# A change to a kernel

A Trainium2 kernel in Tile for eight cores. Each change is traced through the code before it is run; then its result is given, and at the end why.

## The inputs

From the reference program:

~~~python
kernel_name = 'mk_macaron_d1_jaxref_r8_874bb7'
~~~

The reference program's inputs, by name, type and shape, before any split over the cores:

~~~text
L0_attn_x: bfloat16 [4, 512, 128]
L0_attn_attn_W: bfloat16 [128, 256]
L0_attn_attn_b: bfloat16 [256]
L0_attn_freq_W: bfloat16 [256, 64]
L0_attn_freq_b: bfloat16 [64]
L0_attn_out_W: bfloat16 [128, 128]
L0_attn_out_b: bfloat16 [128]
L0_attn_proj_W: bfloat16 [128, 128]
L0_attn_proj_b: bfloat16 [128]
L0_attn_identity: bfloat16 [128]
L0_ffn_norm_weight: bfloat16 [128]
L0_ffn_router_w: bfloat16 [8, 128]
L0_ffn_router_b: bfloat16 [8]
L0_ffn_fc1_w: bfloat16 [8, 512, 128]
L0_ffn_fc1_b: bfloat16 [8, 512]
L0_ffn_fc2_w: bfloat16 [8, 128, 512]
L0_ffn_fc2_b: bfloat16 [8, 128]
~~~

## The kernel

This version passes the check below.

~~~python
import contextlib
import math
import concourse.bass as bass
from concourse import mybir
F32 = mybir.dt.float32
BF = mybir.dt.bfloat16
F16 = mybir.dt.float16
I32 = mybir.dt.int32
I16 = mybir.dt.int16
ALU = mybir.AluOpType
ACT = mybir.ActivationFunctionType
AX = mybir.AxisListType
ALL = [list(range(8))]
PASSES = 5
NJ = 16
NT1 = 17.0
TURN = 65536.0
SCALE = TURN / (2.0 * math.pi)
MAGIC = 12582912.0
def input_shard_spec():
    e8 = ("core_a", "core_b", "hbm")
    return {
        "L0_attn_x": (("core_a", "core_b"), None, None),
        "L0_ffn_fc1_w": (e8, None, None),
        "L0_ffn_fc1_b": (e8, None),
        "L0_ffn_fc2_w": (e8, None, None),
        "L0_ffn_fc2_b": (e8, None),
    }
def kernel(tc, ins, outs):
    nc = tc.nc
    x = ins["L0_attn_x"]
    V, S, G_, P = nc.vector, nc.scalar, nc.gpsimd, nc.tensor
    ET = mybir.EngineType
    LNEXP = "natural_log_exp_and_others"
    msched = contextlib.ExitStack()
    msched.enter_context(tc.manual_schedule(engines={ET.DVE, ET.PE, ET.Activation}))
    S.preload_act_table_set(LNEXP)
    with tc.sbuf_pool(name="sb", bufs=1) as sb:
        def T(name, shape, dt=F32):
            return sb.tile(shape, dt, name=name)
        def bcast(dst, src, pattern, stream, kind="repeat"):
            with tc.collective(replica_groups=ALL, shared_outs=[dst], sems=1, stream=stream) as cc:
                (recv,) = cc.sems
                inc = cc.remote_dma_broadcast_einops(dst, src, remote_sem=recv, **{kind: pattern})
                cc.wait_inc(recv, inc, acquire=[dst])
        def col(ap):
            return ap.rearrange("(p o) -> p o", o=1)
        ones = T("ones", [128, 128], BF)
        V.memset(ones[:], 1.0)
        vpid = V.partition_id()
        par = V.snap(vpid % 2)
        xa = T("xa", [128, 4, 128], BF)
        nc.sync.dma_start(out=xa[:], in_=x[0].rearrange("(p r) c -> p r c", r=4))
        wr8 = T("wr8", [8, 128], BF)
        S.dma_start(out=wr8[:], in_=ins["L0_ffn_router_w"][:, :])
        nw8 = T("nw8", [8, 128], BF)
        nc.sync.dma_start(out=nw8[:], in_=ins["L0_ffn_norm_weight"][:].partition_broadcast(8))
        nw = T("nw", [128, 1], BF)
        nc.sync.dma_start(out=nw[:], in_=col(ins["L0_ffn_norm_weight"][:]))
        f1w = T("f1w", [128, 4, 128], BF)
        S.dma_start(out=f1w[:], in_=ins["L0_ffn_fc1_w"][0].rearrange("(p k) h -> p k h", k=4))
        rb = T("rb", [128, 8], BF)
        nc.sync.dma_start(out=rb[:], in_=ins["L0_ffn_router_b"][:].partition_broadcast(128))
        f2w = T("f2w", [128, 512], BF)
        S.dma_start(out=f2w[:], in_=ins["L0_ffn_fc2_w"][0])
        aw = T("aw", [128, 256], BF)
        nc.sync.dma_start(out=aw[:], in_=ins["L0_attn_attn_W"][:, :])
        ow = T("ow", [128, 128], BF)
        nc.sync.dma_start(out=ow[:], in_=ins["L0_attn_out_W"][:, :])
        wf = T("wf", [128, 2, 64], BF)
        nc.sync.dma_start(out=wf[:], in_=ins["L0_attn_freq_W"][:, :].rearrange("(t c) f -> c t f", t=2))
        f1b = T("f1b", [128, 4], BF)
        nc.sync.dma_start(out=f1b[:], in_=ins["L0_ffn_fc1_b"][0].rearrange("(p k) -> p k", k=4))
        bq = T("bq", [128, 1], BF)
        nc.sync.dma_start(out=bq[:], in_=col(ins["L0_attn_attn_b"][0:128]))
        obc = T("obc", [128, 1], BF)
        nc.sync.dma_start(out=obc[:], in_=col(ins["L0_attn_out_b"][:]))
        idc = T("idc", [128, 1], BF)
        nc.sync.dma_start(out=idc[:], in_=col(ins["L0_attn_identity"][:]))
        fbr = T("fbr", [128, 64], BF)
        nc.sync.dma_start(out=fbr[:], in_=ins["L0_attn_freq_b"][:].partition_broadcast(128))
        f2b = T("f2b", [128, 128], BF)
        nc.sync.dma_start(out=f2b[:], in_=ins["L0_ffn_fc2_b"][0].partition_broadcast(128))
        bv = T("bv", [128, 128], BF)
        nc.sync.dma_start(out=bv[:], in_=ins["L0_attn_attn_b"][128:256].partition_broadcast(128))
        obr = T("obr", [128, 128], BF)
        nc.sync.dma_start(out=obr[:], in_=ins["L0_attn_out_b"][:].partition_broadcast(128))
        pw = T("pw", [128, 128], BF)
        nc.sync.dma_start(out=pw[:], in_=ins["L0_attn_proj_W"][:, :])
        pbr = T("pbr", [128, 128], BF)
        nc.sync.dma_start(out=pbr[:], in_=ins["L0_attn_proj_b"][:].partition_broadcast(128))
        idb = T("idb", [128, 128], BF)
        G_.memset(idb[:], 0.0)
        G_.affine_select(out=idb[:], in_=idb[:], compare_op=ALU.not_equal, fill=1.0,
                         base=0, pattern=[[-1, 128]], channel_multiplier=1)
        id8 = T("id8", [8, 8])
        cen = T("cen", [128, 128], BF)
        nwf = T("nwf", [128, 1])
        f1bf = T("f1bf", [128, 4])
        eps10 = T("eps10", [128, 1])
        eps5 = T("eps5", [128, 1])
        on1 = ones[:]
        row1 = ones[0:1, :]
        wn8 = T("wn8", [8, 128])
        wsum = T("wsum", [8, 2])
        wc8 = T("wc8", [8, 128])
        class Banks:
            def __init__(self, name):
                self.pool = tc.psum_pool(name=name, bufs=1, reuse_waits="tile")
                self.ps = self.pool.__enter__()
            def r(self):
                return self.ps.tile([128, 512], F32, name="r", bufs=2)
            def tr(self, n=128):
                return self.r()[:, 0:n // 2].bitcast(BF)
            def one(self, name):
                return self.ps.tile([128, 512], F32, name=name)
            def close(self):
                self.pool.__exit__(None, None, None)
        B = Banks("psm")
        wrT = T("wrT", [128, 8])
        x0b = T("x0b", [128, 2, 128], BF)
        def stats(tag, xin, mul, eps):
            st = T("st" + tag, [128, 2, 6])
            mv = T("mv" + tag, [128, 2, 2])
            bs = T("bs" + tag, [128, 2])
            rs = T("rs" + tag, [128, 2])
            for t in range(2):
                V.bn_stats(out=st[:, t, :], in_=xin[t])
            for t in range(2):
                V.bn_aggr(out=mv[:, t, :], in_=st[:, t, :])
            S.activation(out=bs[:], in_=mv[:, :, 1], func=ACT.Ln, scale=mul, bias=eps[:, 0:1])
            S.activation(out=rs[:], in_=bs[:], func=ACT.Exp, scale=-0.5)
            return mv, rs
        def front(tag, xin, mv, rs, xt, lbank, tbank, early):
            pk = T("pk" + tag, [128, 16])
            src = lbank[:, 0:16].rearrange("p (t e) -> p t e", t=2)
            xn = T("xn" + tag, [128, 2, 128], BF)
            xall = [T("xall%d" % t + tag, [128, 8, 128], BF) for t in range(2)]
            xTb = [T("xTb%d" % t + tag, [128, 128], BF) for t in range(2)]
            pxn = [None, None]
            def norm(t):
                V.tensor_scalar(out=xn[:, t, :], in0=xin[t], scalar1=mv[:, t, 0:1],
                                scalar2=rs[:, t:t + 1], op0=ALU.subtract, op1=ALU.mult)
            def turn(t):
                pxn[t] = tbank(t)
                return P.transpose(pxn[t], xn[:, t, :], idb[:])
            def send(t):
                V.tensor_copy(xTb[t][:], pxn[t])
                bcast(xall[t][:], xTb[t][:], "R p f -> S p R f", "x%d" % t)
            def logits():
                for t in range(2):
                    l = P.matmul(src[:, t, :], lhsT=xt[t], rhs=wrT[:], start=True, stop=True)
                return l
            lg = T("lg" + tag, [128, 2, 8])
            nmx = T("nmx" + tag, [128, 2])
            ex = T("ex" + tag, [128, 2, 8])
            sm = T("sm" + tag, [128, 2])
            rsm = T("rsm" + tag, [128, 2])
            p = T("p" + tag, [128, 8, 2])
            if early:
                norm(0)
                turn(0)
                norm(1)
                turn(1)
                S.activation(out=e18[:], in_=q18[:], func=ACT.Exp)
                V.tensor_copy(wrT[:], pr)
                V.tensor_copy(nwf[:], nw[:])
                send(0)
                send(1)
                f1trans()
                lastp = logits()
                f2p = f2trans()
                V.tensor_scalar(out=cen[:], in0=idb[:], scalar1=-1.0 / 128, scalar2=None, op0=ALU.add)
            else:
                logits()
            for t in range(2):
                V.scalar_tensor_tensor(out=lg[:, t, :], in0=src[:, t, :], scalar=rs[:, t:t + 1], in1=rb[:],
                                       op0=ALU.mult, op1=ALU.add)
            V.tensor_reduce(out=nmx[:], in_=lg[:], axis=AX.X, op=ALU.max, negate=True)
            if early:
                V.tensor_copy(f2T[:].rearrange("p k f -> p (k f)"), f2p)
            else:
                norm(0)
                norm(1)
                turn(0)
                lastp = turn(1)
            for t in range(2):
                laste = S.activation(out=ex[:, t, :], in_=lg[:, t, :], func=ACT.Exp, bias=nmx[:, t:t + 1])
            V.tensor_reduce(out=sm[:], in_=ex[:], axis=AX.X, op=ALU.add)
            if not early:
                send(0)
            V.reciprocal(out=rsm[:], in_=sm[:])
            lastv = V.tensor_tensor(out=p[:].rearrange("p e t -> p t e"), in0=ex[:],
                                    in1=rsm[:].unsqueeze(2).to_broadcast([128, 2, 8]), op=ALU.mult)
            bcast(pk[:].rearrange("p (r t) -> p r t", t=2), p[:], "R p S t -> S p R t", "z", "rearrange")
            if not early:
                send(1)
            return p, pk, xall, ex, (lastv, laste, lastp)
        x0s = [x0b[:, t, :] for t in range(2)]
        xtA = T("xtA", [128, 256])
        f1T = T("f1T", [128, 4, 128], BF)
        f2T = T("f2T", [128, 4, 128], BF)
        w3 = T("w3", [128, 384], BF)
        wqm = T("wqm", [128, 256], BF)
        wqf, wmf, wvc = wqm[:, 0:128], wqm[:, 128:256], w3[:, 256:384]
        bqf = T("bqf", [128, 128])
        bru = T("bru", [128, 128], BF)
        idr = T("idr", [128, 128], BF)
        win = T("win", [128, 256], BF)
        wf2 = wf[:].rearrange("c t f -> c (t f)")
        i18 = T("i18", [128, 18])
        jp1 = i18[:, 1:17]
        q18 = T("q18", [128, 18])
        r18 = T("r18", [128, 18])
        e18 = T("e18", [128, 18])
        d17 = T("d17", [128, 17])
        dw = T("dw", [128, 16])
        def search(tag, pk, fill):
            pc = B.one("pc")[:, 0:64]
            thr, lo, w, base = e18[:, 1:17], None, None, None
            for it in range(PASSES):
                def tl(name, n=1):
                    return T("%s%d" % (name, it) + tag, [128, n])
                mk = T("mk%d" % (it % 2) + tag, [128, 16, NJ], BF)
                V.tensor_tensor(out=mk[:], in0=pk[:].unsqueeze(2).to_broadcast([128, 16, NJ]),
                                in1=thr.unsqueeze(1).to_broadcast([128, 16, NJ]), op=ALU.is_ge)
                for g in range(4):
                    P.matmul(pc, lhsT=on1, rhs=mk[:, 4 * g:4 * g + 4, :], start=(g == 0), stop=(g == 3))
                if 0 < it < PASSES - 1:
                    wq, base = tl("wq"), tl("base", NJ)
                    V.tensor_scalar(out=wq[:], in0=w[:], scalar1=1.0 / NT1, scalar2=None, op0=ALU.mult)
                    V.scalar_tensor_tensor(out=base[:], in0=jp1, scalar=wq[:, 0:1], in1=lo[:].to_broadcast([128, NJ]),
                                           op0=ALU.mult, op1=ALU.add)
                fill(it)
                cn = tl("cn", NJ)
                V.tensor_reduce(out=cn[:], in_=pc.rearrange("p (i j) -> p j i", i=4), axis=AX.X, op=ALU.add)
                jk, nlo = tl("jk", NJ), tl("lo")
                if it == 0:
                    jk2, nw = tl("jk2", NJ), tl("w")
                    V.scalar_tensor_tensor(out=jk[:], in0=cn[:], scalar=256.0, in1=dw[:],
                                           op0=ALU.is_ge, op1=ALU.mult, accum_out=nw[:])
                    V.scalar_tensor_tensor(out=jk2[:], in0=cn[:], scalar=256.0, in1=d17[:, 0:16],
                                           op0=ALU.is_ge, op1=ALU.mult, accum_out=nlo[:])
                    nthr = tl("thr", NJ)
                    V.scalar_tensor_tensor(out=nthr[:], in0=jp1, scalar=nw[:, 0:1], in1=nlo[:].to_broadcast([128, NJ]),
                                           op0=ALU.mult, op1=ALU.add)
                    w = nw
                else:
                    n = tl("n")
                    V.tensor_scalar(out=jk[:], in0=cn[:], scalar1=256.0, scalar2=None, op0=ALU.is_ge,
                                    op1=ALU.add, accum_out=n[:])
                    if it < PASSES - 1:
                        nthr = tl("thr", NJ)
                        V.scalar_tensor_tensor(out=nthr[:], in0=w[:].to_broadcast([128, NJ]), scalar=n[:, 0:1],
                                               in1=base[:], op0=ALU.mult, op1=ALU.add)
                    V.scalar_tensor_tensor(out=nlo[:], in0=n[:], scalar=w[:, 0:1], in1=lo[:],
                                           op0=ALU.mult, op1=ALU.add)
                    if it < PASSES - 1:
                        w = wq
                lo, thr = nlo, nthr[:]
                yield
            gk = T("gk" + tag, [128, 16], BF)
            V.scalar_tensor_tensor(out=gk[:], in0=pk[:], scalar=lo[:, 0:1], in1=pk[:], op0=ALU.is_ge, op1=ALU.mult)
            gr = T("gr" + tag, [128, 8, 2], BF)
            bcast(gr[:], gk[:].rearrange("p (r t) -> p r t", t=2), "R p S t -> S p R t", "g", "rearrange")
            gkf = T("gkf" + tag, [128, 16])
            V.tensor_copy(gkf[:], gk[:])
            yield gkf, gr
        def ffn(tag, xall, pk, fill):
            hTs = [T("hT%d" % t + tag, [128, 4, 1024], BF) for t in range(2)]
            pys = {}
            def fc1(n):
                t, k = n // 4, n % 4
                ph = B.ps.tile([128, 1024], F32, name="ph", bufs=2)
                for hf in range(2):
                    P.matmul(ph[:, hf * 512:(hf + 1) * 512], lhsT=f1T[:, k, :],
                             rhs=xall[t][:, hf * 4:(hf + 1) * 4, :], start=True, stop=True)
                return S.activation(out=hTs[t][:, k, :], in_=ph[:], func=ACT.Gelu, bias=f1bf[:, k:k + 1])
            def fc2(t, ks):
                gs = (1, 0)
                if ks[0] == 0:
                    if t == 1:
                        ph = B.ps.tile([128, 1024], F32, name="ph", bufs=2)
                    for g in gs:
                        b = B.r()[:] if t == 0 else ph[:, g * 512:(g + 1) * 512]
                        pys[t, g] = b.rearrange("p (r f) -> p r f", r=4)
                        P.matmul(pys[t, g], lhsT=row1, rhs=f2b[0:1].unsqueeze(1).to_broadcast([1, 4, 128]),
                                 start=True, stop=False)
                for k in ks:
                    for g in gs:
                        for i in range(4):
                            r = 4 * g + i
                            P.matmul(pys[t, g][:, i, :], lhsT=hTs[t][:, k, r * 128:(r + 1) * 128], rhs=f2T[:, k, :],
                                     start=False, stop=(k == 3 and i == 3))
            yes = [T("ye%d" % t + tag, [128, 8, 128], BF) for t in range(2)]
            yr = [T("yr%d" % t + tag, [128, 8, 128], BF) for t in range(2)]
            def gated(t, g, eng):
                gv = gkf[:].rearrange("p (r t) -> p r t", t=2)[:, 4 * g:4 * g + 4, t]
                if eng is V:
                    V.tensor_tensor(out=yes[t][:, 4 * g:4 * g + 4, :], in0=pys[t, g],
                                    in1=gv.unsqueeze(2).to_broadcast([128, 4, 128]), op=ALU.mult)
                else:
                    for i in range(4):
                        S.activation(out=yes[t][:, 4 * g + i, :], in_=pys[t, g][:, i, :], func=ACT.Copy,
                                     scale=gv[:, i:i + 1])
            def send(t):
                bcast(yr[t][:], yes[t][:], "R p S f -> S p R f", "y%d" % t, "rearrange")
            sr = search(tag, pk, fill)
            fc1(0)
            fc1(1)
            next(sr)
            fc1(2)
            next(sr)
            fc1(3)
            fc2(0, (0,))
            fc1(4)
            next(sr)
            fc2(0, (1,))
            fc1(5)
            fc2(0, (2,))
            next(sr)
            fc1(6)
            fc2(0, (3,))
            last = fc1(7)
            next(sr)
            fc2(1, (0, 1, 2))
            gkf, gr = next(sr)
            fc2(1, (3,))
            gated(0, 1, V)
            gated(0, 0, V)
            send(0)
            gsum = T("gsum" + tag, [128, 2])
            g2 = T("g2" + tag, [128, 2])
            rg = T("rg" + tag, [128, 2])
            V.tensor_reduce(out=gsum[:], in_=gr[:].rearrange("p e t -> p t e"), axis=AX.X, op=ALU.add)
            V.tensor_scalar(out=g2[:], in0=gsum[:], scalar1=1e-9, scalar2=2.0, op0=ALU.max, op1=ALU.mult)
            V.reciprocal(out=rg[:], in_=g2[:])
            gated(1, 1, S)
            gated(1, 0, V)
            send(1)
            fill(PASSES)
            warm(24, B.one("pw"))
            return yr, rg
        def combine(t, yr, po):
            for e in range(8):
                P.matmul(po, lhsT=idb[:], rhs=yr[t][:, e, :], start=(e == 0), stop=(e == 7))
        def residual(out, po, rg, t, xin):
            V.scalar_tensor_tensor(out=out, in0=po, scalar=rg[:, t:t + 1], in1=xin, op0=ALU.mult, op1=ALU.add)
        def warm(n, bank):
            for _ in range(n):
                P.matmul(bank[:, 0:128], lhsT=on1, rhs=on1, start=True, stop=True)
        wb = B.ps.tile([128, 1024], F32, name="ph", bufs=2)
        warm(21, wb)
        V.memset(eps10[:], 1e-10)
        V.memset(eps5[:], 1e-5)
        G_.iota(i18[:], pattern=[[1, 18]], base=0, channel_multiplier=0, allow_small_or_imprecise_dtypes=True)
        G_.tensor_scalar(out=q18[:], in0=i18[:], scalar1=-1.0, scalar2=16.0, op0=ALU.mult, op1=ALU.add)
        G_.tensor_scalar(out=r18[:], in0=q18[:], scalar1=10.0, scalar2=0.0, op0=ALU.subtract, op1=ALU.max)
        G_.tensor_tensor(out=r18[:], in0=r18[:], in1=r18[:], op=ALU.mult)
        G_.tensor_scalar(out=r18[:], in0=r18[:], scalar1=-3.1, scalar2=None, op0=ALU.mult)
        G_.tensor_scalar(out=q18[:], in0=q18[:], scalar1=-0.5, scalar2=None, op0=ALU.mult)
        G_.tensor_tensor(out=q18[:], in0=q18[:], in1=r18[:], op=ALU.add)
        V.tensor_copy(x0b[:], xa[:].rearrange("p (k r) c -> p k r c", r=2)[:, :, bass.ds(par, 1), :]
                      .rearrange("p k o c -> p k (o c)"))
        pxt = B.tr(256)
        for t in range(2):
            P.transpose(pxt[:, t * 128:(t + 1) * 128], x0s[t], idb[:])
        warm(13, wb)
        S.copy(xtA[:], pxt)
        V.tensor_copy(id8[:], idb[0:8, 0:8])
        mvA, rsA = stats("fA", x0s, 1.0 + 1e-5, eps10)
        V.scalar_tensor_tensor(out=wn8[:], in0=wr8[:], scalar=1.0, in1=nw8[:], op0=ALU.mult, op1=ALU.mult,
                               accum_out=wsum[:, 0:1])
        V.tensor_scalar(out=wsum[:, 1:2], in0=wsum[:, 0:1], scalar1=1.0 / 128, scalar2=None, op0=ALU.mult)
        V.tensor_scalar(out=wc8[:], in0=wn8[:], scalar1=wsum[:, 1:2], scalar2=None, op0=ALU.subtract)
        pr = B.one("pc")[:, 0:8]
        P.transpose(pr, wc8[:], id8[:])
        def f1trans():
            pt = B.one("pc")[:, 0:256].bitcast(BF)
            for k in range(4):
                P.transpose(pt[:, k * 128:(k + 1) * 128], f1w[:, k, :], idb[:])
            S.activation(out=f1T[:].rearrange("p k f -> p (k f)"), in_=pt, func=ACT.Copy, scale=nwf[:, 0:1])
        def f2trans():
            pt = B.tr(512)
            for k in range(4):
                P.transpose(pt[:, k * 128:(k + 1) * 128], f2w[:].rearrange("p (f k) -> p f k", k=4)[:, :, k], idb[:])
            return pt
        pA, pkA, xallA, exA, _ = front("A", x0s, mvA, rsA, [xtA[:, 0:128], xtA[:, 128:256]], B.one("pw"),
                                       lambda t: B.tr(), True)
        pair = vpid // 2
        src01 = [V.snap(9 - 9 * par + 2 * pair), V.snap(7 * par + 2 * pair + 1)]
        gdum = T("gdum", [128, 1])
        S.activation(out=gdum[:], in_=exA[:, 1, 0:1], func=ACT.Gelu)
        V.tensor_tensor(out=d17[:], in0=e18[:, 1:18], in1=e18[:, 0:17], op=ALU.subtract)
        V.tensor_copy(f1bf[:], f1b[:])
        V.tensor_tensor(out=dw[:], in0=d17[:, 1:17], in1=d17[:, 0:16], op=ALU.subtract)
        p3 = B.r()
        P.matmul(p3[:, 0:128], lhsT=aw[:, 0:128], rhs=cen[:], start=True, stop=True)
        P.matmul(p3[:, 128:256], lhsT=ow[:], rhs=idb[:], start=True, stop=True)
        P.matmul(p3[:, 256:384], lhsT=cen[:], rhs=aw[:, 128:256], start=True, stop=True)
        V.tensor_scalar(out=dw[:], in0=dw[:], scalar1=1.001 / NT1, scalar2=None, op0=ALU.mult)
        warm(10, wb)
        tot = T("tot", [128, 128])
        hib = T("hib", [128, 128], BF)
        e4 = T("e4", [128, 2])
        shm = T("shm", [128, 128], BF)
        xid = T("xid", [128, 130], BF)
        win0 = T("win0", [128, 128], BF)
        pbs = []
        def fill(it):
            pb = pbs[0] if pbs else None
            if it == 0:
                pb = B.one("pw")
                pbs.append(pb)
                P.matmul(pb[:, 0:128], lhsT=bq[:].to_broadcast([128, 128]), rhs=wf2, start=True, stop=True)
                P.matmul(pb[:, 128:256], lhsT=obc[:].to_broadcast([128, 128]), rhs=wf2, start=True, stop=True)
                P.matmul(pb[:, 256:320], lhsT=idc[:].to_broadcast([128, 128]), rhs=wf[:, 0, :], start=True, stop=True)
                V.tensor_copy(w3[:], p3[:, 0:384])
            elif it == 1:
                V.memset(idr[:], 0.0)
                V.tensor_scalar(out=bqf[:], in0=pb[:, 0:128], scalar1=SCALE, scalar2=None, op0=ALU.mult)
                V.tensor_scalar(out=tot[:, 0:64], in0=fbr[:], scalar1=SCALE, scalar2=None, op0=ALU.mult)
            elif it == 2:
                V.tensor_scalar(out=bru[:], in0=pb[:, 128:256], scalar1=SCALE, scalar2=None, op0=ALU.mult)
                V.tensor_scalar(out=tot[:, 64:128], in0=fbr[:], scalar1=SCALE, scalar2=TURN / 4, op0=ALU.mult, op1=ALU.add)
            elif it == 3:
                V.tensor_scalar(out=idr[0:1].rearrange("p (h f) -> p h f", h=2),
                                in0=pb[0:1, 256:320].unsqueeze(1).to_broadcast([1, 2, 64]), scalar1=SCALE, scalar2=None,
                                op0=ALU.mult)
                V.tensor_copy(hib[:], tot[:])
            elif it == 4:
                V.tensor_copy(idr[64:65, :], tot[64:65, :])
                V.tensor_tensor(out=idr[96:97, :], in0=tot[96:97, :], in1=hib[96:97, :], op=ALU.subtract)
            elif it == 5:
                p2 = B.one("pc")
                for h in range(2):
                    P.matmul(p2[:, h * 128:(h + 1) * 128], lhsT=w3[:, h * 128:(h + 1) * 128], rhs=wf2, start=True, stop=True)
                V.tensor_scalar(out=wqm[:], in0=p2[:, 0:256], scalar1=SCALE, scalar2=None, op0=ALU.mult)
                V.memset(idr[32:33, :], MAGIC)
                V.memset(e4[:], 0.0)
                V.memset(xid[:], 0.0)
                V.memset(e4[0:1, 0:1], 1.0)
                for i in range(1, 4):
                    V.memset(e4[32 * i:32 * i + 1, 0:2], 1.0)
                V.tensor_copy(xid[:, 1:129], idb[:])
                for h in range(2):
                    V.tensor_scalar(out=win[:, h * 128:(h + 1) * 128], in0=ones[:], scalar1=e4[:, h:h + 1], scalar2=None,
                                    op0=ALU.mult)
                V.tensor_copy(shm[:], xid[:, bass.ds(par, 128)])
                V.tensor_copy(win0[:], win[:, bass.ds(127 + par, 128)])
        yrA, rgA = ffn("A", xallA, pkA, fill)
        S.preload_act_table_set(LNEXP)
        x1 = T("x1", [128, 2, 128])
        x1b = T("x1b", [128, 2, 128], BF)
        x1T = T("x1T", [128, 256], BF)
        ua0 = T("ua0", [128, 2, 64], BF)
        ub0 = T("ub0", [128, 2, 2, 64], BF)
        uall = T("uall", [128, 2, 8, 64], BF)
        vv = T("vv", [128, 2, 128])
        st = T("sta", [128, 2, 6])
        mv = T("mva", [128, 2, 2])
        bs = T("bsa", [128, 2])
        rs = T("rsa", [128, 2])
        pus, pos = [None, None], [None, None]
        for t in range(2):
            pos[t] = B.r()[:, 0:128]
            combine(t, yrA, pos[t])
            residual(x1b[:, t, :], pos[t], rgA, t, x0b[:, t, :])
            pt = B.one("pw" if t else "pc")[:, 0:64].bitcast(BF)
            P.transpose(pt, x1b[:, t, :], idb[:])
            S.copy(x1T[:, t * 128:(t + 1) * 128], pt)
            V.bn_stats(out=st[:, t, :], in_=x1b[:, t, :])
            V.bn_aggr(out=mv[:, t, :], in_=st[:, t, :])
            S.activation(out=bs[:, t:t + 1], in_=mv[:, t, 1:2], func=ACT.Ln, bias=eps5[:, 0:1])
            S.activation(out=rs[:, t:t + 1], in_=bs[:, t:t + 1], func=ACT.Exp, scale=-0.5)
            pu = B.ps.tile([128, 1024], F32, name="ph", bufs=2)
            pus[t] = pu
            P.matmul(pu[:, 0:128], lhsT=x1T[:, t * 128:(t + 1) * 128], rhs=wqf, start=True, stop=True)
            P.matmul(pu[:, 512:640], lhsT=x1T[:, t * 128:(t + 1) * 128], rhs=wvc, start=True, stop=True)
            V.scalar_tensor_tensor(out=ua0[:, t, :], in0=pu[:, 0:64], scalar=rs[:, t:t + 1], in1=bqf[:, 0:64],
                                   op0=ALU.mult, op1=ALU.add)
            bcast(uall[:, t], ua0[:, t, :], "R p f -> S p R f", "u%d" % t)
            if t == 0:
                warm(8, B.one("pc"))
                residual(x1[:, 0, :], pos[0], rgA, 0, x0b[:, 0, :])
        for t in range(2):
            V.scalar_tensor_tensor(out=ub0[:, t], in0=pus[t][:, 64:128].unsqueeze(1).to_broadcast([128, 2, 64]),
                                   scalar=rs[:, t:t + 1], in1=bqf[:, 64:128].unsqueeze(1).to_broadcast([128, 2, 64]),
                                   op0=ALU.mult, op1=ALU.add)
        residual(x1[:, 1, :], pos[1], rgA, 1, x0b[:, 1, :])
        for t in range(2):
            V.scalar_tensor_tensor(out=vv[:, t, :], in0=pus[t][:, 512:640], scalar=rs[:, t:t + 1], in1=bv[:],
                                   op0=ALU.mult, op1=ALU.add)
        sdum = T("sdum", [128, 1])
        S.activation(out=sdum[:], in_=rs[:, 0:1], func=ACT.Sin, scale=1e-6)
        msched.close()
        B.close()
        xd = T("xd", [128, 2, 128])
        xl = T("xl", [128, 2, 128])
        def upper(a, t):
            return a[:, t, :].bitcast(BF).rearrange("p (n two) -> p n two", two=2)[:, :, 1]
        for t in range(2):
            G_.tensor_tensor(out=xd[:, t, :], in0=x1[:, t, :], in1=upper(x1, t), op=ALU.subtract)
            G_.tensor_tensor(out=xl[:, t, :], in0=xd[:, t, :], in1=upper(xd, t), op=ALU.subtract)
        uap = T("uap", [128, 2, 2, 64], BF)
        upr = uall[:].rearrange("p t r f -> p (t r) f")
        for t in range(2):
            V.tensor_copy(uap[:, t], upr[:, bass.ds(src01[t], 1), :].to_broadcast([128, 2, 64]))
        def half(u, a):
            return u[:, a].rearrange("p d f -> p (d f)")
        pse_pool = tc.psum_pool(name="pse", bufs=1, reuse_waits="tile")
        pse = pse_pool.__enter__()
        U, D, R, pzz, ppx, ppt = ([None, None] for _ in range(6))
        xt2 = [T("xt2%d" % t, [128, 128]) for t in range(2)]
        nxt = [None, None]
        def const(step, t):
            pf = pse.tile([128, 128], F32, name="pf%d" % t, bufs=2)[:]
            if step == 0:
                w = win0[:] if t == 0 else win[:, 128:256]
            else:
                sh = (1 - t) if step == 1 else 1 << (step - 2)
                w = win[:, 128 - sh:256 - sh]
            P.matmul(pf, lhsT=idr[:], rhs=w, start=True, stop=False)
            nxt[t] = pf
        yT = T("yT", [128, 2, 128], BF)
        with tc.manual_schedule(engines={ET.PE, ET.Activation, ET.DVE}):
            for t in range(2):
                const(0, t)
            for step in range(9):
                newU, newD = [None, None], [None, None]
                for t in range(2):
                    pf = nxt[t]
                    if step == 0:
                        P.matmul(pf, lhsT=half(ub0, t), rhs=idb[:], start=False, stop=False)
                        P.matmul(pf, lhsT=half(uap, t), rhs=(shm if t == 0 else idb)[:], start=False, stop=True)
                    else:
                        src, sh = (1 - t, 1 - t) if step == 1 else (t, 1 << (step - 2))
                        P.matmul(pf, lhsT=half(U[t], 1), rhs=D[t][:], start=False, stop=False)
                        P.matmul(pf[:, sh:128], lhsT=half(U[src], 0), rhs=D[src][:, 0:128 - sh], start=False, stop=True)
                    zz = pse.tile([128, 128], F32, name="zz%d" % t)[:]
                    P.matmul(zz, lhsT=row1, rhs=obr[0:1, :], start=True, stop=False)
                    uu = pse.tile([128, 128], F32, name="uu%d" % t)[:]
                    P.matmul(uu, lhsT=row1, rhs=(bru if step < 8 else pbr)[0:1, :], start=True, stop=False)
                    if step == 8:
                        for a in (x1, xd, xl):
                            P.matmul(uu, lhsT=idb[:], rhs=upper(a, t), start=False, stop=False)
                    s = sb.tile([128, 128], BF, name="s%d" % t, bufs=2)
                    low = pf.bitcast(I16).rearrange("p (n two) -> p n two", two=2)[:, :, 0]
                    lsin = S.activation(out=s[:], in_=low, func=ACT.Sin, scale=2.0 * math.pi / TURN * (1.0 - 2e-7))
                    P.matmul(zz, lhsT=s[:], rhs=ow[:], start=False, stop=True)
                    pzz[t] = zz
                    if step < 8:
                        P.matmul(uu, lhsT=s[:], rhs=wmf, start=False, stop=True)
                        const(step + 1, t)
                        us = sb.tile([128, 2, 2, 64], BF, name="us%d" % t, bufs=2)
                        S.copy(us[:], uu.rearrange("p (a f) -> p a f", a=2).unsqueeze(2).to_broadcast([128, 2, 2, 64]))
                        newU[t] = us
                    else:
                        ppx[t] = uu
                    m = sb.tile([128, 1], F32, name="m%d" % t, bufs=2)
                    V.tensor_reduce(out=m[:], in_=zz, axis=AX.X, op=ALU.max, apply_absolute_value=True)
                    me = sb.tile([128, 1], F32, name="me%d" % t, bufs=2)
                    V.tensor_scalar(out=me[:], in0=m[:], scalar1=1e-6, scalar2=None, op0=ALU.add)
                    r = sb.tile([128, 1], F32, name="r%d" % t, bufs=2)
                    V.reciprocal(out=r[:], in_=me[:])
                    R[t] = r
                    if step < 8:
                        d = sb.tile([128, 128], BF, name="d%d" % t, bufs=2)
                        V.tensor_scalar(out=d[:], in0=idb[:], scalar1=r[:, 0:1], scalar2=None, op0=ALU.mult)
                        newD[t] = d
                    else:
                        yy = T("yy%d" % t, [128, 128], BF)
                        V.scalar_tensor_tensor(out=yy[:], in0=zz, scalar=r[:, 0:1], in1=vv[:, t, :],
                                               op0=ALU.mult, op1=ALU.mult)
                        pzz[t] = yy
                U, D = newU, newD
            S.preload_act_table_set(LNEXP)
            pyt = [None, None]
            for t in range(2):
                ppt[t] = pse.tile([128, 128], F32, name="pf%d" % t, bufs=2)[:]
                P.matmul(ppt[t], lhsT=pbr[0:1, :], rhs=row1, start=True, stop=False)
                for a in (x1, xd, xl):
                    P.matmul(ppt[t], lhsT=upper(a, t), rhs=idb[:], start=False, stop=False)
                pyt[t] = pse.tile([128, 128], F32, name="pf%d" % t, bufs=2)[:, 0:64].bitcast(BF)
                P.transpose(pyt[t], pzz[t][:], idb[:])
            for t in range(2):
                S.copy(yT[:, t, :], pyt[t])
                P.matmul(ppx[t], lhsT=yT[:, t, :], rhs=pw[:], start=False, stop=True)
                P.matmul(ppt[t], lhsT=pw[:], rhs=yT[:, t, :], start=False, stop=True)
            for t in range(2):
                S.copy(xt2[t][:], ppt[t])
            mvB, rsB = stats("fB", ppx, 1.0 + 1e-5, eps10)
            pB, pkB, xallB, exB, lastsB = front("B", ppx, mvB, rsB, [xt2[0][:], xt2[1][:]],
                                                pse.tile([128, 128], F32, name="zz0"),
                                                lambda t: pse.tile([128, 128], F32, name="pf%d" % t, bufs=2)[:, 0:64].bitcast(BF),
                                                False)
        x2 = T("x2", [128, 2, 128])
        with tc.issue_after(lastsB[1].ins):
            for t in range(2):
                S.copy(x2[:, t, :], ppx[t])
        gdum2 = T("gdum2", [128, 1])
        S.activation(out=gdum2[:], in_=exB[:, 1, 0:1], func=ACT.Gelu)
        pse_pool.__exit__(None, None, None)
        B = Banks("psn")
        x3 = T("x3", [128, 2, 128], BF)
        with tc.manual_schedule(engines={ET.DVE, ET.PE, ET.Activation}):
            yrB, rgB = ffn("B", xallB, pkB, lambda it: None)
            for t in range(2):
                po = B.r()[:, 0:128]
                combine(t, yrB, po)
                residual(x3[:, t, :], po, rgB, t, x2[:, t, :])
        B.close()
        ov = outs[0].rearrange("b (p k r) c -> p b k (r c)", k=2, r=2)
        for t in range(2):
            every = T("every%d" % t, [128, 8, 128], BF)
            bcast(every[:], x3[:, t, :], "R p f -> S p R f", "o%d" % t)
            ev = every[:].rearrange("p (b r) c -> p b (r c)", r=2)
            for h in range(2):
                (nc.sync if h else nc.scalar).dma_start(out=ov[:, 2 * h:2 * h + 2, t, :], in_=ev[:, 2 * h:2 * h + 2])
~~~

## The check

Each version is built for the chip and then run in the instruction-level simulator with its race detector on. The run must end, and the outputs must be finite and agree with the reference within bounds. A version can fail by a data race, a semaphore race, a deadlock, NaN or inf, wrong values, a read of memory that it has not written, or a refusal by the build. The simulator fills memory that was never written with NaN and refuses most reads of bytes that still belong to an earlier tile. Tile gives a tile its slot at its first write; tiles of one tag take their slots in the order in which the code first writes them, while other ready work may be reordered; a deadlock over slots is found when the kernel is built.

## Change 1, to the kernel above

~~~diff
--- before.py
+++ after.py
@@ -308,8 +308,11 @@
             sr = search(tag, pk, fill)
             fc1(0)
             fc1(1)
+            wbs = [B.one("pw")]
+            warm(18, wbs[0])
             next(sr)
             fc1(2)
+            warm(8, wbs[0])
             next(sr)
             fc1(3)
             fc2(0, (0,))
@@ -410,7 +413,7 @@
         def fill(it):
             pb = pbs[0] if pbs else None
             if it == 0:
-                pb = B.one("pw")
+                pb = B.r()
                 pbs.append(pb)
                 P.matmul(pb[:, 0:128], lhsT=bq[:].to_broadcast([128, 128]), rhs=wf2, start=True, stop=True)
                 P.matmul(pb[:, 128:256], lhsT=obc[:].to_broadcast([128, 128]), rhs=wf2, start=True, stop=True)
~~~

### Trace

1. The diff, hunk by hunk.
- Hunk 1, in `ffn` (runs for A and B): `wbs = [B.one("pw")]` takes a tile of tag `pw` (one slot, one bank). 18 matmuls go into its columns 0:128 before the first `next(sr)`, and 8 more follow `fc1(2)`.
- Hunk 2, in `fill(0)` (A only): `pb` moves from tag `pw` to tag `r` (`bufs=2`, one bank each). Its columns 0:320 are written by PE and read by later fills.

2. PSUM space: `r` takes 2 banks, `ph` [128,1024] F32 takes 2 x 2 = 4, `pc` 1 and `pw` 1. That is 8 of 8. No tag or size is added, so the total is unchanged, and tag `r` has no third bank to grow into.

3. Is the new `pw` tile safe in ffn A? The prior `pw` tile is the `lbank` of `front("A", ...)`. It is written by `logits()` and last read by the two `scalar_tensor_tensor` lines that form `lg`. DVE issues these before the search, and they need no later PE work. The warm matmuls write what nobody reads. Their operand `on1` is `ones`, set by `V.memset(ones[:], 1.0)`, with a 128x128 bf16 stationary and N=128, which is legal. The last warm on this tile comes after `fc1(2)`, well before `warm(24, B.one("pw"))`, so that later tile gets its slot. With `pb` gone from `pw`, no other `pw` tile comes between. This closes.

4. Is `warm` bound when `ffn` runs? `def warm` stands below `def ffn` but above `yrA, rgA = ffn(...)`, so the name exists by the call. Fine.

5. The `r` tiles of pool `psm` up to `fc2(0, (0,))`, in order of first write:
- r1 `pxt`; r2 and r3 from `turn(0)` and `turn(1)`; r4 from `f2trans`; r5 `p3`.
- r6 is now `pb`, in `fill(0)`.
- r7 and r8 are `pys[0,1]` and `pys[0,0]`, in `fc2(0, (0,))`, through `b = B.r()[:] if t == 0`.

With two slots, r6 needs one freed by r4, whose reader is `V.tensor_copy(f2T..., f2p)` inside `front`. That has been issued by then. r6 gets its slot while r5 holds the other.

6. When is r5 freed? Its last read is `V.tensor_copy(w3[:], p3[:, 0:384])` in `fill(0)`. DVE reaches it after the it=0 mask and needs nothing later from PE. So r7 can take r5's slot.

7. When is r6 (`pb`) freed? Its readers are `bqf` from `pb[:, 0:128]` in `fill(1)`, `bru` from `pb[:, 128:256]` in `fill(2)`, and `idr[0:1]` from `pb[0:1, 256:320]` in `fill(3)`. The release comes only after `fill(3)`.

8. Where do these stand against `fc2(0, (0,))`? The sequence in `ffn` is: `next(sr)` (it=0, `fill(0)`), `fc1(2)`, warm 8, `next(sr)` (it=1, `fill(1)`), `fc1(3)`, `fc2(0, (0,))`, `fc1(4)`, `next(sr)` (it=2, `fill(2)`), `fc2(0,(1,))`, `fc1(5)`, `fc2(0,(2,))`, `next(sr)` (it=3, `fill(3)`). So r7 and r8 are first written before `fill(2)` and `fill(3)` have read `pb`.

9. Can r8 find a slot otherwise? r7 is held until `gated(0, 1, V)`, after the whole search, and r6 until `fill(3)`. Three `r` tiles must be live on two slots. r8's first matmul, `P.matmul(pys[t, g], lhsT=row1, ...)` with g=0, therefore waits for the `idr[0:1]` read.

10. Could that read run early? The block is under `tc.manual_schedule(engines={ET.DVE, ET.PE, ET.Activation})`, so PE and DVE keep the written order. On DVE, the `fill(3)` read stands after the it=2 `cn` reduction, `V.tensor_reduce(out=cn[:], in_=pc...)`, and the it=3 mask that uses its `thr`. The it=2 `cn` needs the four it=2 matmuls into `pc`. On PE those stand after `fc2(0, (0,))`, behind the stalled matmul. The cycle is: r8 matmul -> release of `pb` -> `fill(3)` on DVE -> it=2 `cn` -> it=2 count matmuls on PE -> r8 matmul. Nothing printed breaks it.

11. Previously `pb` sat in `pw`, whose next tile was requested only at `warm(24, ...)`, after `fill(5)`, so no such wait existed. Does ffn B share the trouble? There `fill` is `lambda it: None`, no `pb` is made, and r7 and r8's counterparts take both slots freely. B is clean.

12. Weighing: the new `pw` warms are harmless. The `r` tag is short by one slot in ffn A on every schedule that keeps the written engine order. The fault needs no timing and would be met while slots are assigned at build. No stale read or race comes first, because the slot wait itself protects the bytes. The forecast is a deadlock over the `r` slots.

Verdict before the run: it deadlocks (chance of passing: 4 in 100).

### Result

The version deadlocked.

~~~text
concourse.bass_interp.DeadlockException: Deadlock detected!
Tile r_426 (needed by I-427, InstMatmult from kernel.py::287) is waiting for a slot of tag 'r' (without tag= or offset=, a tile's tag is its name) of pool 'psm' (bufs=2); all of that tag's slots are held by r_371, r_424.
If the tiles on a line above must be live at the same time, raise bufs= for their tag or give some of them another tag.
Core 0, ins I-428, InstMatmult from kernel.py::293 deadlocked waiting for instruction I-427, InstMatmult from kernel.py::287 to start in instruction I-428
Core 0, ins I-429, InstMatmult from kernel.py::293 deadlocked waiting for instruction I-428, InstMatmult from kernel.py::293 to start in instruction I-429
Core 0, ins I-430, InstMatmult from kernel.py::293 deadlocked waiting for instruction I-429, InstMatmult from kernel.py::293 to start in instruction I-430
Core 0, ins I-432, InstMatmult from kernel.py::293 deadlocked waiting for instruction I-427, InstMatmult from kernel.py::287 to start in instruction I-432
Core 0, ins I-433, InstMatmult from kernel.py::293 deadlocked waiting for instruction I-427, InstMatmult from kernels/tile_own_c
~~~

## Trying a fix

Steps 9 and 10 found this. Tile r_426 is `pys[0, 0]`, first written by I-427. By creation order, holder r_424 is `pys[0, 1]` and r_371 is `pb`. The repair must end `pb`'s reads before `fc2(0, (0,))`, so `fill(0)` copies its 320 columns to SBUF.

~~~diff
--- before.py
+++ after.py
@@ -415,9 +415,11 @@
             if it == 0:
                 pb = B.r()
-                pbs.append(pb)
                 P.matmul(pb[:, 0:128], lhsT=bq[:].to_broadcast([128, 128]), rhs=wf2, start=True, stop=True)
                 P.matmul(pb[:, 128:256], lhsT=obc[:].to_broadcast([128, 128]), rhs=wf2, start=True, stop=True)
                 P.matmul(pb[:, 256:320], lhsT=idc[:].to_broadcast([128, 128]), rhs=wf[:, 0, :], start=True, stop=True)
                 V.tensor_copy(w3[:], p3[:, 0:384])
+                pbc = T("pbc", [128, 320])
+                V.tensor_copy(pbc[:], pb[:, 0:320])
+                pbs.append(pbc)
             elif it == 1:
                 V.memset(idr[:], 0.0)
~~~

Both `r` slots are now released by DVE copies in `fill(0)`, which need only earlier matmuls, so `pys[0, 1]` and `pys[0, 0]` find slots. All 320 copied columns are written on 128 partitions, and the F32 copy keeps the values. `pbc` adds 1280 bytes per partition and no PSUM. Later fills read `pbc` through the same slices. The remaining risk is a second fault hidden by the deadlock; none was found in the `pw` order. Chance of passing: 93 in 100.

The patched version passed the check.

The run confirms that the patched version builds and passes the check; it was not run on a chip. The patch cures the fault and keeps both warm runs and `pb` in tag `r`. It gives up 1280 bytes of SBUF per partition and puts one more DVE copy before the it=0 `cn`. "The repair must end `pb`'s reads" is too strong: columns 128:448 of `wbs[0]` could hold `pb`, which was not run.

## Why change 1 failed

The deciding rule comes from the code and the message. Tag `r` has `bufs=2`, and a third live tile must wait for a release, which here stands behind the waiting matmul in the engines' written order.

In the original passing kernel `pb` sat in `pw`, whose next tile is requested at `warm(24, B.one("pw"))`, after `fill(5)`.

On a chip. The build stops while the instructions are being ordered, so no program exists and nothing reaches a chip.

The trace in hindsight. The forecast was right, and by the real cause. Steps 7 to 10 decided it, and the recount agrees with them, with the 8 banks of step 2 and with the order of the `r` tiles in step 5.

Step 10 took the written order from `manual_schedule`, whose body is not printed. The failing run bears this out for PE, through I-428 and I-427; the message prints no DVE instruction. The trace named no second fault, and the patched version showed none. It kept the `pw` warms and left ffn B as it was, so its pass agrees with steps 3 and 11, which the failing version could not test because its build stopped first.

To carry over. When a tile moves to another tag, count the tiles of that tag live between its first write and its last use. Where they outnumber `bufs`, check whether the last use of every holder stands, through the engines' written order and the data it needs, behind the first write that needs the slot.
